# A change to a kernel

A Trainium2 kernel in raw Bass. Each change is traced through the code before it is run; then its result is given, and at the end why.

## The inputs

From the reference program:

~~~python
kernel_name = 'mk_cond_resid_d1_seqx_r2_45fdf4'
_drawn_inputs = setup_inputs
def setup_inputs(seed: int=0):
    np.random.seed(seed)
    _w = jnp.asarray
    def _rec_inputs():
        import jax
        import jax.numpy as jnp
        _rk = jax.random.key(seed)
        x = -0.000125 + 0.9999 * jax.random.normal(jax.random.fold_in(_rk, 1), (32, 512, 512), jnp.float32)
        _lenS = 512 - jax.random.randint(jax.random.fold_in(_rk, 7), (32,), 0, max(1, 512 // 4) + 1, jnp.int32)
        _lenS2 = 512 - jax.random.randint(jax.random.fold_in(_rk, 8), (32,), 0, max(1, 512 // 4) + 1, jnp.int32)
        cond_1024 = -0.00493535 + 1.00056 * jax.random.normal(jax.random.fold_in(_rk, 11), (32, 512), jnp.float32)
        return (x, cond_1024)
    x, cond_1024 = _rec_inputs()
    def _L0_cond_setup():
        import jax, jax.numpy as jnp
        import numpy as np
        import math
        N, T, D, H = (64, 256, 512, 512)
        key = jax.random.key(seed)
        k1, k2, k3, k4 = jax.random.split(key, 4)
        x = jax.random.normal(k1, (N, T, D), dtype=jnp.float32)
        h0 = jax.random.normal(k2, (N, H), dtype=jnp.float32)
        Wx = jax.random.normal(k3, (D, 4 * H), dtype=jnp.float32) / math.sqrt(D)
        Wh = jax.random.normal(k4, (H, 4 * H), dtype=jnp.float32) / math.sqrt(H)
        b = jnp.zeros((4 * H,), dtype=jnp.float32)
        return {'x': x, 'h0': h0, 'Wx': Wx, 'Wh': Wh, 'b': b}
    _L0_cond_all = _L0_cond_setup()
    _L0_cond_in = {k: v for k, v in _L0_cond_all.items() if k in ('Wx', 'Wh', 'b')}
    del _L0_cond_all
    return {'x': x, 'cond_1024': cond_1024, 'L0_cond_Wx': _L0_cond_in['Wx'], 'L0_cond_Wh': _L0_cond_in['Wh'], 'L0_cond_b': _L0_cond_in['b']}
def setup_inputs(seed=0):
    import zlib
    import numpy as np
    out = dict(_drawn_inputs(seed))
    spreads = {'L0_cond_b': (0.0, 0.1)}
    factors = {}
    for name, (base, spread) in spreads.items():
        noise = np.random.default_rng([zlib.crc32(name.encode()), seed]).standard_normal(out[name].shape)
        drawn = base * np.exp(spread * noise) if base else spread * noise
        out[name] = jnp.asarray(drawn.astype(out[name].dtype))
    for name, factor in factors.items():
        out[name] = (out[name] * factor).astype(out[name].dtype)
    return out
~~~

## The kernel

This version passes the check below.

~~~python
from contextlib import ExitStack
import concourse.bass as bass
from concourse import mybir
ALU = mybir.AluOpType
ACT = mybir.ActivationFunctionType
F32 = mybir.dt.float32
F16 = mybir.dt.float16
P = 128
GATES = 4
WSCALE = 64.0
CHUNK = 8
GROUP = 4
SLOTS = 4
BODY = 4
PLAIN = 16
PAIR0, GROUP0 = PLAIN // 2, PLAIN // GROUP
P_A11, P_S1, P_S2, P_A12, P_S3, P_S4, P_A22 = range(7)
W_B11, W_B12, W_B21, W_B22 = P_A11, 7, P_A12, P_S4
EARLY, LATE = slice(0, 3), slice(3, 7)
W_PLACE = {W_B11: (0, 0), W_B12: (0, 1), W_B21: (2, 0), W_B22: (2, 1),
           P_S3: (2, 1), P_S1: (0, 1), P_S2: (0, 0), P_A22: (2, 0)}
FORMED = tuple((n, k) for n in (P_S3, P_S1, P_S2, P_A22) for k in range(2))
FORM_AT = (None, 0, 1, 2, 2, 3, 4, 5)
CAST_AT = (3, 4, 5, 6, 7, 8, 9, 10)
REST_AT = (6, 6, 7, 8, 10, 11, 12, 14)
BIAS_AT = 9
A11, S1, S2, A21, A12, S3, S4, A22 = range(8)
F_EARLY, F_LATE = slice(0, 3), slice(4, 8)
def lstm_residual(nc, x, h0, w_x, w_h, bias, out):
    N, T, D = x.shape
    H = h0.shape[1]
    J = D // P
    assert D == H and J * N == P and w_x.shape[1] == GATES * H
    G = GATES * P
    HALF = G // 2
    B = P // 2
    RING = CHUNK * SLOTS
    CHUNKS = T // CHUNK
    assert T % CHUNK == 0 and CHUNK == 2 * GROUP and CHUNKS > SLOTS and GROUP == 4 and BODY == 4
    X_DMA = 16 * J
    UNSCALE = 1.0 / WSCALE
    x_v = [x[:, :, j * P:(j + 1) * P] for j in range(J)]
    out_v = [out[:, :, j * P:(j + 1) * P] for j in range(J)]
    w_v = [w.rearrange("(p k) c -> k p c", k=J)[k] for w in (w_x, w_h) for k in range(J)]
    with ExitStack() as ctx:
        def sb(name, shape, dt):
            return ctx.enter_context(nc.sbuf_tensor(name, shape, dt))
        def psum(name, shape, dt):
            return ctx.enter_context(nc.psum_tensor(name, shape, dt))
        def sem(name):
            return ctx.enter_context(nc.semaphore(name))
        xw_hi = sb("xw_hi", [P, 8, 2, J, HALF], F16)
        xw_lo = sb("xw_lo", [P, 8, 2, J, HALF], F16)
        hw_hi = sb("hw_hi", [P, J, J, G], F16)
        hw_lo = sb("hw_lo", [P, J, J, G], F16)
        w_raw = sb("w_raw", [P, 2 * J, GATES * H], F32)
        bias_raw = sb("bias_raw", [P, G], F32)
        bias_diff = sb("bias_diff", [P, HALF], F32)
        zeros = sb("zeros", [P, G], F16)
        x_ring = sb("x_ring", [P, RING * P], F32)
        h0_raw = sb("h0_raw", [P, P], F32)
        x_now = sb("x_now", [P, GROUP * P], F32)
        x_blocks = sb("x_blocks", [P, 2, 2, 8, B], F32)
        xT_hi = sb("xT_hi", [P, 2, 7, B], F16)
        xT_lo = sb("xT_lo", [P, 2, 7, B], F16)
        xp_hi = sb("xp_hi", [P, GROUP, J, N], F16)
        xp_lo = sb("xp_lo", [P, GROUP, J, N], F16)
        s1t1 = sb("s1t1", [P, HALF], F32)
        h_hi = sb("h_hi", [P, P], F16)
        h_lo = sb("h_lo", [P, P], F16)
        h_full = sb("h_full", [P, GROUP, P], F32)
        hT_hi = sb("hT_hi", [P, P], F16)
        hT_lo = sb("hT_lo", [P, P], F16)
        i_f = sb("i_f", [P, 2 * P], F32)
        g_gate = sb("g_gate", [P, P], F32)
        o_gate = sb("o_gate", [P, P], F32)
        c_state = sb("c_state", [P, P], F32)
        i_g = sb("i_g", [P, P], F32)
        f_c = sb("f_c", [P, P], F32)
        tanh_c = sb("tanh_c", [P, P], F32)
        if_even = [psum(f"if_even{p}", [P, G], F32) for p in range(2)]
        if_odd = [psum(f"if_odd{p}", [P, G], F32) for p in range(2)]
        og_even = psum("og_even", [P, G], F32)
        og_odd = psum("og_odd", [P, G], F32)
        s1t1_sum = psum("s1t1_sum", [P, G], F32)
        unused = psum("unused", [P, G], F32)
        w_loaded = [sem(f"w_loaded{n}") for n in range(2 * J)]
        bias_loaded = sem("bias_loaded")
        h0_loaded = sem("h0_loaded")
        x_first_loaded = sem("x_first_loaded")
        x_loaded = sem("x_loaded")
        out_stored = sem("out_stored")
        w_diff_ready = sem("w_diff_ready")
        xw_hi_ready = [sem(f"xw_hi_ready{n}") for n in range(8)]
        xw_lo_ready = [sem(f"xw_lo_ready{n}") for n in range(8)]
        hw_hi_ready = sem("hw_hi_ready")
        hw_lo_ready = sem("hw_lo_ready")
        bias_diff_ready = sem("bias_diff_ready")
        zeros_ready = sem("zeros_ready")
        banks_open = sem("banks_open")
        c_zeroed = sem("c_zeroed")
        x_now_ready = sem("x_now_ready")
        x_blocks_ready = sem("x_blocks_ready")
        xp_hi_ready = sem("xp_hi_ready")
        xp_ready = sem("xp_ready")
        plain_seeded = sem("plain_seeded")
        early_hi_ready = sem("early_hi_ready")
        early_ready = sem("early_ready")
        late_hi_ready = sem("late_hi_ready")
        late_ready = sem("late_ready")
        a11_done = sem("a11_done")
        s1_done = sem("s1_done")
        s2_done = sem("s2_done")
        s3_done = sem("s3_done")
        a22_done = sem("a22_done")
        seeded = sem("seeded")
        if_even_ready = sem("if_even_ready")
        s1t1_ready = sem("s1t1_ready")
        og_even_ready = sem("og_even_ready")
        og_odd_ready = sem("og_odd_ready")
        if_gates_ready = sem("if_gates_ready")
        og_gates_ready = sem("og_gates_ready")
        if_ready = sem("if_ready")
        g_ready = sem("g_ready")
        o_ready = sem("o_ready")
        i_g_ready = sem("i_g_ready")
        c_ready = sem("c_ready")
        tanh_c_ready = sem("tanh_c_ready")
        h_hi_ready = sem("h_hi_ready")
        h_full_ready = sem("h_full_ready")
        h_lo_ready = sem("h_lo_ready")
        hT_hi_ready = sem("hT_hi_ready")
        hT_lo_ready = sem("hT_lo_ready")
        out_ready = sem("out_ready")
        block = ctx.enter_context(nc.Block())
        def steps(engine, step, body=CHUNK, begin=0):
            with nc.Fori(begin, T // body - 1, engines=(engine,), hint_back_edge=True) as c:
                for s in range(body):
                    step(c * body + s, s, body, c)
            for s in range(body):
                step(T - body + s, s, body - 1 - s, T // body - 1)
        def blocks_count(group, n):
            if isinstance(group, int) and group < GROUP0:
                return group * 2 + min(n, 2)
            return group * 6 + (n - 4 * GROUP0)
        def ring_of(group):
            return bass.ds(group % (RING // GROUP) * (GROUP * P), GROUP * P)
        def in_ring(j, slot, first=0, count=CHUNK):
            rows = x_ring[j * N:(j + 1) * N, bass.ds(slot * (CHUNK * P) + first * P, count * P)]
            return rows.rearrange("n (t f) -> n t f", f=P)
        def load_first(engine, j):
            engine.dma_start(in_ring(j, 0, 0, GROUP), x_v[j][:, 0:GROUP, :]).then_inc(x_first_loaded, 16)
        def load_bias(engine, j):
            src = bias.rearrange("(o g f) -> o g f", o=1, g=GATES)[:, :, j * P:(j + 1) * P]
            engine.dma_start(bias_raw[j * N:(j + 1) * N, :].rearrange("p (g f) -> p g f", g=GATES),
                             src.broadcast_to([N, GATES, P])).then_inc(bias_loaded, 16)
        @block.sync
        def _(sp):
            def load_x(slot, t0):
                for j in range(J):
                    sp.dma_start(in_ring(j, slot), x_v[j][:, bass.ds(t0, CHUNK), :]).then_inc(x_loaded, 16)
            def store(slot, t0, first=0, count=CHUNK):
                for j in range(J):
                    sp.dma_start(out_v[j][:, bass.ds(t0 + first, count), :],
                                 in_ring(j, slot, first, count)).then_inc(out_stored, 16)
            def chunk(c, loads=True):
                slot, t_out, t_in = c % SLOTS, c * CHUNK, (c + SLOTS) * CHUNK
                if not isinstance(c, int):
                    slot, t_out, t_in = sp.snap(slot), sp.snap(t_out), sp.snap(t_in)
                sp.wait_ge(out_ready, c * CHUNK + CHUNK)
                store(slot, t_out)
                if loads:
                    sp.wait_ge(x_loaded, (c + SLOTS) * X_DMA)
                    sp.wait_ge(out_stored, c * X_DMA + X_DMA)
                    load_x(slot, t_in)
            for j in range(J // 2):
                load_first(sp, j)
            for j in range(J // 2):
                load_bias(sp, j)
            for n in range(2 * J):
                sp.dma_start(w_raw[:, n, :], w_v[n]).then_inc(w_loaded[n], 16)
            for j in range(J):
                sp.dma_start(in_ring(j, 0, GROUP, GROUP), x_v[j][:, GROUP:CHUNK, :]).then_inc(x_loaded, 16)
            for c in range(1, SLOTS):
                sp.wait_ge(x_loaded, c * X_DMA)
                load_x(c, c * CHUNK)
            with sp.Fori(0, CHUNKS - SLOTS) as c:
                chunk(c)
            for c in range(CHUNKS - SLOTS, CHUNKS - 1):
                chunk(c, loads=False)
            slot = (CHUNKS - 1) % SLOTS
            sp.wait_ge(out_ready, T - GROUP)
            store(slot, T - CHUNK, 0, GROUP)
            sp.wait_ge(out_ready, T - 1)
            store(slot, T - CHUNK, GROUP, GROUP - 1)
            sp.wait_ge(out_ready, T)
            sp.dma_start(out[:, T - 1, :].rearrange("n (j f) -> j n f", j=J),
                         x_ring[:, ((slot + 1) * CHUNK - 1) * P:(slot + 1) * CHUNK * P]).then_inc(out_stored, 16)
            sp.wait_ge(out_stored, (CHUNKS + 1) * X_DMA + 16)
        @block.tensor
        def _(pe):
            def product(bank, n, pair, first=0, last=6, start=False):
                for g in range(first, last):
                    part, k = divmod(g, 2)
                    x_part, w_part = ((xT_hi, xw_hi), (xT_hi, xw_lo), (xT_lo, xw_hi))[part]
                    for j in range(J):
                        mm = nc.tensor.matmul(bank[j * N:(j + 1) * N, 0:HALF], x_part[:, pair, n, k * N:(k + 1) * N],
                                              w_part[:, n, k, j, :], start=start and g == 0, stop=False,
                                              skip_group_check=True)
                return mm
            def recur_add(bank, half, hT, w, k):
                for j in range(J):
                    mm = nc.tensor.matmul(bank[j * N:(j + 1) * N, 0:HALF], hT[:, k * N:(k + 1) * N],
                                          w[:, k, j, half * HALF:(half + 1) * HALF],
                                          start=False, stop=False, skip_group_check=True)
                return mm
            def plain_add(bank, part, half, w, slot, k):
                n = ((W_B11, W_B12), (W_B21, W_B22))[k // 2][half]
                for j in range(J):
                    nc.tensor.matmul(bank[j * N:(j + 1) * N, 0:HALF], part[:, slot, k, :], w[:, n, k % 2, j, :],
                                     start=False, stop=False, skip_group_check=True)
            def banks_of(s):
                return (if_odd[s // 2 % 2], og_odd) if s % 2 else (if_even[s // 2 % 2], og_even)
            def plain(t, s):
                banks = banks_of(s)
                now = t + 1 if isinstance(t, int) else pe.snap(t + 1)
                pe.wait_ge(plain_seeded, now)
                pe.wait_ge(xp_ready, now)
                for half in range(2):
                    for part, w in ((xp_hi, xw_hi), (xp_hi, xw_lo), (xp_lo, xw_hi)):
                        for k in range(J):
                            plain_add(banks[half], part, half, w, s % GROUP, k)
            def keep_going():
                for _ in range(3):
                    for j in range(J):
                        nc.tensor.matmul(unused[j * N:(j + 1) * N, :], zeros[:, 0:N], zeros[:, :],
                                         start=True, stop=True)
            def first_step():
                banks = (if_even[0], og_even)
                pe.wait_ge(plain_seeded, 1)
                pe.wait_ge(xp_ready, 1)
                for k in range(J):
                    for half in range(2):
                        n = ((W_B11, W_B12), (W_B21, W_B22))[k // 2][half]
                        pe.wait_ge(xw_hi_ready[n], k % 2 + 1)
                        plain_add(banks[half], xp_hi, half, xw_hi, 0, k)
                        plain_add(banks[half], xp_lo, half, xw_hi, 0, k)
                        pe.wait_ge(xw_lo_ready[n], k % 2 + 1)
                        plain_add(banks[half], xp_hi, half, xw_lo, 0, k)
                    keep_going()
                pe.wait_ge(hT_lo_ready, 1)
                for k in range(J):
                    pe.wait_ge(hw_hi_ready, (k + 1) * J)
                    for half in range(2):
                        recur_add(banks[half], half, hT_hi, hw_hi, k)
                        recur_add(banks[half], half, hT_lo, hw_hi, k)
                    if k == J - 1:
                        keep_going()
                    pe.wait_ge(hw_lo_ready, k + 1)
                    for half in range(2):
                        mm = recur_add(banks[half], half, hT_hi, hw_lo, k)
                        if k == J - 1:
                            mm.then_inc((if_gates_ready, og_gates_ready)[half], 1)
                    if k < J - 1:
                        keep_going()
            def recur(t, s):
                now = t + 1 if isinstance(t, int) else pe.snap(t + 1)
                banks = banks_of(s)
                pe.wait_ge(hT_hi_ready, now)
                for half in range(2):
                    for w in (hw_hi, hw_lo):
                        for k in range(J):
                            recur_add(banks[half], half, hT_hi, w, k)
                    if not half:
                        pe.wait_ge(hT_lo_ready, now)
                    for k in range(J):
                        mm = recur_add(banks[half], half, hT_lo, hw_hi, k)
                    mm.then_inc((if_gates_ready, og_gates_ready)[half], 1)
            def open_pair(q, p):
                pe.wait_ge(seeded, q + (1 - PAIR0))
                pe.wait_ge(early_ready, q + (1 - PAIR0))
                product(if_odd[p], P_A11, p).then_inc(a11_done, 1)
            def middle(q, p):
                if isinstance(q, int) and q == PAIR0:
                    pe.wait_ge(xw_lo_ready[P_S1], 2)
                    pe.wait_ge(xw_lo_ready[P_S2], 2)
                else:
                    pe.wait_ge(s1t1_ready, q - PAIR0)
                product(s1t1_sum, P_S1, p, start=True).then_inc(s1_done, 1)
                pe.wait_ge(if_even_ready, q + (1 - PAIR0))
                product(if_odd[p], P_S2, p).then_inc(s2_done, 1)
                pe.wait_ge(late_ready, q + (1 - PAIR0))
                product(if_even[p], P_A12, p, last=3)
            def close_even(q, p):
                if isinstance(q, int) and q == PAIR0:
                    pe.wait_ge(xw_lo_ready[P_S3], 2)
                pe.wait_ge(og_even_ready, q + (1 - PAIR0))
                product(if_odd[p], P_S3, p).then_inc(s3_done, 1)
                product(if_even[p], P_A12, p, first=3)
                product(og_even, P_S4, p)
            def close_odd(q, p):
                pe.wait_ge(og_odd_ready, q + (1 - PAIR0))
                product(if_odd[p], P_A22, p).then_inc(a22_done, 1)
            def step(t, s, left, c, plain_steps=0):
                q, p = c * (BODY // 2) + s // 2, s // 2 % 2
                if isinstance(t, int) and t == 0:
                    first_step()
                else:
                    recur(t, s)
                if plain_steps > 1:
                    plain(t + 1, (s + 1) % BODY)
                if s % 2 == 0:
                    if left >= 3 and plain_steps <= 2:
                        middle(q + 1, 1 - p)
                    if plain_steps <= 0:
                        close_odd(q, p)
                else:
                    if left >= 2 and plain_steps <= 1:
                        close_even(q + 1, 1 - p)
                    if left >= 4 and plain_steps <= 3:
                        open_pair(q + 2, p)
            pe.wait_ge(zeros_ready, 1)
            for bank in (*if_even, *if_odd, og_even, og_odd):
                mm = nc.tensor.matmul(bank[:, :], zeros[:, 0:P], zeros[:, :], start=True, stop=True)
            mm.then_inc(banks_open, 1)
            for t in range(BODY):
                step(t, t, BODY, 0, PLAIN - t)
            with nc.Fori(1, PLAIN // BODY - 1, engines=(mybir.EngineType.PE,), hint_back_edge=True) as c:
                for s in range(BODY):
                    step(c * BODY + s, s, BODY, c, PLAIN)
            for t in range(PLAIN - BODY, PLAIN):
                step(t, t % BODY, BODY, t // BODY, PLAIN - t)
            pe.wait_ge(xw_lo_ready[P_A22], 2)
            steps(mybir.EngineType.PE, step, BODY, begin=PLAIN // BODY)
        @block.scalar
        def _(act):
            def seed(p):
                nc.scalar.activation(if_odd[p][:, 0:HALF], bias_raw[:, 0:HALF], ACT.Copy,
                                     scale=WSCALE).then_inc(seeded, 1)
            def seed_plain(t):
                i_f_bank, og_bank = (if_odd[t // 2 % 2], og_odd) if t % 2 else (if_even[t // 2 % 2], og_even)
                nc.scalar.activation(i_f_bank[:, 0:HALF], bias_raw[:, 0:HALF], ACT.Copy, scale=WSCALE)
                nc.scalar.activation(og_bank[:, 0:HALF], bias_raw[:, HALF:G], ACT.Copy,
                                     scale=WSCALE).then_inc(plain_seeded, 1)
            def copy_even(q, p):
                act.wait_ge(a11_done, q + (1 - PAIR0))
                nc.scalar.activation(if_even[p][:, 0:HALF], if_odd[p][:, 0:HALF], ACT.Copy).then_inc(if_even_ready, 1)
            def copy_x(group):
                nc.scalar.activation(x_now[:, :], x_ring[:, ring_of(group)], ACT.Copy).then_inc(x_now_ready, 1)
            def cast_plain(t):
                act.wait_ge(x_blocks_ready, blocks_count(t // GROUP, 2))
                first = (A11, A21)[t % 2]
                nc.scalar.activation(xp_hi[:, t % GROUP, :, :].rearrange("p (h k) e -> p h (k e)", h=2),
                                     x_blocks[:, t // GROUP % 2, t // 2 % 2, first:first + 5:4, :],
                                     ACT.Copy).then_inc(xp_hi_ready, 1)
            def cast_early(group, pair):
                act.wait_ge(x_blocks_ready, blocks_count(group, 6))
                nc.scalar.activation(xT_hi[:, pair % 2, EARLY, :], x_blocks[:, pair // 2 % 2, pair % 2, F_EARLY, :],
                                     ACT.Copy).then_inc(early_hi_ready, 1)
            def cast_late(group, pair):
                act.wait_ge(x_blocks_ready, blocks_count(group, 6))
                nc.scalar.activation(xT_hi[:, pair % 2, LATE, :], x_blocks[:, pair // 2 % 2, pair % 2, F_LATE, :],
                                     ACT.Copy).then_inc(late_hi_ready, 1)
            def step(t, s, left, c):
                q, r = c * (CHUNK // 2) + s // 2, s // 2
                plain_steps = PLAIN - t if isinstance(t, int) else 0
                i_f_bank, og_bank = (if_odd[r % 2], og_odd) if s % 2 else (if_even[r % 2], og_even)
                act.wait_ge(if_gates_ready, t + 1)
                nc.scalar.activation(i_f[:, :], i_f_bank[:, 0:2 * P], ACT.Sigmoid,
                                     scale=UNSCALE).then_inc(if_ready, 1)
                act.wait_ge(og_gates_ready, t + 1)
                nc.scalar.activation(g_gate[:, :], og_bank[:, P:2 * P], ACT.Tanh,
                                     scale=UNSCALE).then_inc(g_ready, 1)
                nc.scalar.activation(o_gate[:, :], og_bank[:, 0:P], ACT.Sigmoid,
                                     scale=UNSCALE).then_inc(o_ready, 1)
                if s % 2 and left >= 4 and plain_steps <= 3:
                    act.wait_ge(if_ready, t + 1)
                    seed(r % 2)
                act.wait_ge(c_ready, t + 1)
                nc.scalar.activation(tanh_c[:, :], c_state[:, :], ACT.Tanh).then_inc(tanh_c_ready, 1)
                if plain_steps > 2:
                    act.wait_ge(o_ready, t + 1)
                    seed_plain(t + 2)
                if plain_steps > GROUP:
                    cast_plain(t + GROUP)
                if s % 2:
                    if left >= 4 and plain_steps <= 3:
                        copy_even(q + 2, r % 2)
                    if left >= 6 and plain_steps <= 5:
                        cast_early(c * 2 + (s + 5) // GROUP, r + 3)
                if s % GROUP == 0 and left >= CHUNK:
                    if s == 0:
                        act.wait_ge(x_loaded, (c + 2) * X_DMA)
                    act.wait_ge(x_blocks_ready, blocks_count(c * 2 + s // GROUP + 1, 6))
                    copy_x(c * 2 + s // GROUP + 2)
                if s % 2 == 0 and left >= 5 and plain_steps <= 4:
                    if plain_steps <= 0:
                        act.wait_ge(a22_done, q + (1 - PAIR0))
                    cast_late(c * 2 + (s + 4) // GROUP, r + 2)
                for piece, (n, k) in enumerate(FORMED):
                    if plain_steps > 0 and CAST_AT[piece] == t:
                        act.wait_ge(w_diff_ready, piece + 1)
                        split_x_hi(n, *W_PLACE[n], k)
            def split_hi(src, dst):
                return nc.scalar.activation(dst, src, ACT.Copy, scale=WSCALE)
            def split_x_hi(n, k0, gates, k):
                split_hi(w_raw[:, k0 + k, gates * HALF * J:(gates + 1) * HALF * J]
                         .rearrange("p (g j f) -> p g j f", g=2, j=J),
                         xw_hi[:, n, k, :, :].rearrange("p j (g f) -> p g j f", g=2)).then_inc(xw_hi_ready[n], 1)
            def split_h_hi(k):
                src = w_raw[:, J + k, :].rearrange("p (g j f) -> p j g f", g=GATES, j=J)
                dst = hw_hi[:, k, :, :].rearrange("p j (g f) -> p j g f", g=GATES)
                for j in range(J):
                    split_hi(src[:, j, :, :], dst[:, j, :, :]).then_inc(hw_hi_ready, 1)
            for j in range(J // 2, J):
                load_first(act, j)
            for j in range(J // 2, J):
                load_bias(act, j)
            act.dma_start(h0_raw[:, :], h0.rearrange("n (j f) -> j n f", j=J)).then_inc(h0_loaded, 16)
            act.preload_act_table_set("sigmoid_and_others")
            act.wait_ge(x_first_loaded, X_DMA)
            copy_x(0)
            cast_plain(0)
            act.wait_ge(bias_loaded, 16 * J)
            act.wait_ge(banks_open, 1)
            seed_plain(0)
            for k in range(J):
                act.wait_ge(w_loaded[k], 16)
                for n in ((W_B11, W_B12), (W_B21, W_B22))[k // 2]:
                    split_x_hi(n, *W_PLACE[n], k % 2)
                if k == 1:
                    for t in range(1, GROUP):
                        cast_plain(t)
                if k == 2:
                    seed_plain(1)
            for k in range(J):
                act.wait_ge(w_loaded[J + k], 16)
                split_h_hi(k)
            act.wait_ge(x_loaded, X_DMA)
            act.wait_ge(x_blocks_ready, 2)
            copy_x(1)
            for t in range(PLAIN):
                step(t, t % CHUNK, CHUNK, t // CHUNK)
            steps(mybir.EngineType.Activation, step, begin=PLAIN // CHUNK)
        @block.vector
        def _(dve):
            def transpose_h(ready, part, to, done, count):
                dve.wait_ge(ready, count)
                nc.vector.transpose(to[:, :].rearrange("p (k e) -> p k e", k=J),
                                    part[:, :].rearrange("p (e k) -> p k e", k=J)).then_inc(done, 1)
            def transpose_x(group, g, odd):
                dve.wait_ge(x_now_ready, group + 1)
                src = x_now[:, :].rearrange("p (q s e k) -> p q s k e", q=2, s=2, k=J)
                first = (A11, A21)[odd]
                dst = x_blocks[:, g % 2, :, first:first + 5:4, :]
                nc.vector.transpose(dst, src[:, :, odd, :, :]).then_inc(x_blocks_ready, 1)
            def combine(group, g, to, a, b, op, after):
                blocks = x_blocks[:, g % 2, :, :, :]
                dve.wait_ge(x_blocks_ready, blocks_count(group, after))
                nc.vector.tensor_tensor(blocks[:, :, to, :], blocks[:, :, a, :], blocks[:, :, b, :],
                                        op).then_inc(x_blocks_ready, 1)
            def combine_first(group, g):
                combine(group, g, S1, A21, A22, ALU.add, 2)
                combine(group, g, S3, A11, A21, ALU.subtract, 2)
            def combine_rest(group, g):
                combine(group, g, S2, S1, A11, ALU.subtract, 3)
                combine(group, g, S4, A12, S2, ALU.subtract, 5)
            def rest_plain(t):
                dve.wait_ge(xp_hi_ready, t + 1)
                first = (A11, A21)[t % 2]
                lo, hi = [a[:, t % GROUP, :, :].rearrange("p (h k) e -> p h (k e)", h=2) for a in (xp_lo, xp_hi)]
                nc.vector.tensor_tensor(lo, x_blocks[:, t // GROUP % 2, t // 2 % 2, first:first + 5:4, :], hi,
                                        ALU.subtract).then_inc(xp_ready, 1)
            def rest_early(q, pair):
                dve.wait_ge(early_hi_ready, q + (1 - PAIR0))
                nc.vector.tensor_tensor(xT_lo[:, pair % 2, EARLY, :], x_blocks[:, pair // 2 % 2, pair % 2, F_EARLY, :],
                                        xT_hi[:, pair % 2, EARLY, :], ALU.subtract).then_inc(early_ready, 1)
            def rest_late(q, pair):
                dve.wait_ge(late_hi_ready, q + (1 - PAIR0))
                nc.vector.tensor_tensor(xT_lo[:, pair % 2, LATE, :], x_blocks[:, pair // 2 % 2, pair % 2, F_LATE, :],
                                        xT_hi[:, pair % 2, LATE, :], ALU.subtract).then_inc(late_ready, 1)
            def take_s1t1(q):
                if isinstance(q, int) and q == PAIR0:
                    dve.wait_ge(bias_diff_ready, 2)
                dve.wait_ge(s1_done, q + (1 - PAIR0))
                nc.vector.tensor_tensor(s1t1[:, :], s1t1_sum[:, 0:HALF], bias_diff[:, :],
                                        ALU.add).then_inc(s1t1_ready, 1)
            def fill_og_even(q, p):
                dve.wait_ge(s2_done, q + (1 - PAIR0))
                dve.wait_ge(s1t1_ready, q + (1 - PAIR0))
                nc.vector.tensor_tensor(og_even[:, 0:HALF], if_odd[p][:, 0:HALF], s1t1[:, :],
                                        ALU.add).then_inc(og_even_ready, 1)
            def fill_og_odd(q, p):
                dve.wait_ge(s3_done, q + (1 - PAIR0))
                nc.vector.tensor_tensor(og_odd[:, 0:HALF], if_odd[p][:, 0:HALF], s1t1[:, :],
                                        ALU.add).then_inc(og_odd_ready, 1)
            def add_out(group, first, count):
                ring = x_ring[:, bass.ds(group % (RING // GROUP) * (GROUP * P) + first * P, count * P)]
                nc.vector.tensor_tensor(ring, ring, h_full[:, first:first + count, :].rearrange("p r f -> p (r f)"),
                                        ALU.add).then_inc(out_ready, count)
            def step(t, s, left, c):
                q, r, group = c * (CHUNK // 2) + s // 2, s // 2, c * 2 + s // GROUP
                now = t + 1 if isinstance(t, int) else dve.snap(t + 1)
                h_now = h_full[:, s % GROUP, :]
                plain_steps = PLAIN - t if isinstance(t, int) else 0
                dve.wait_ge(if_ready, now)
                nc.vector.tensor_tensor(f_c[:, :], i_f[:, P:2 * P], c_state[:, :], ALU.mult)
                dve.wait_ge(g_ready, now)
                nc.vector.tensor_tensor(i_g[:, :], i_f[:, 0:P], g_gate[:, :], ALU.mult).then_inc(i_g_ready, 1)
                dve.wait_ge(i_g_ready, now)
                nc.vector.tensor_tensor(c_state[:, :], i_g[:, :], f_c[:, :], ALU.add).then_inc(c_ready, 1)
                if s % 2 == 0 and left >= 3 and plain_steps <= 2:
                    take_s1t1(q + 1)
                if s % 2 and left >= 2 and plain_steps <= 1:
                    dve.wait_ge(o_ready, now)
                    fill_og_odd(q + 1, (r + 1) % 2)
                dve.wait_ge(tanh_c_ready, now)
                if left:
                    nc.vector.tensor_tensor(h_hi[:, :], o_gate[:, :], tanh_c[:, :],
                                            ALU.mult).then_inc(h_hi_ready, 1)
                    transpose_h(h_hi_ready, h_hi, hT_hi, hT_hi_ready, t + 2)
                nc.vector.tensor_tensor(h_now, o_gate[:, :], tanh_c[:, :], ALU.mult).then_inc(h_full_ready, 1)
                dve.wait_ge(h_full_ready, now)
                if left:
                    nc.vector.tensor_tensor(h_lo[:, :], h_now, h_hi[:, :], ALU.subtract).then_inc(h_lo_ready, 1)
                    transpose_h(h_lo_ready, h_lo, hT_lo, hT_lo_ready, t + 2)
                if s % 2 == 0:
                    if left >= 3 and plain_steps <= 2:
                        fill_og_even(q + 1, (r + 1) % 2)
                    if left >= 5 and plain_steps <= 4:
                        rest_late(q + 2, r + 2)
                elif left >= 6 and plain_steps <= 5:
                    rest_early(q + 3, r + 3)
                if plain_steps > GROUP:
                    rest_plain(t + GROUP)
                if left >= CHUNK:
                    ahead, g = group + 2, s // GROUP
                    whole = not isinstance(ahead, int) or ahead >= GROUP0
                    if s % GROUP == 0:
                        transpose_x(ahead, g, 0)
                    if s % GROUP == 1:
                        transpose_x(ahead, g, 1)
                    if s % GROUP == 1 and whole:
                        combine_first(ahead, g)
                    if s % GROUP == 2 and whole:
                        combine_rest(ahead, g)
                if left == 1:
                    add_out(group, 0, GROUP - 1)
                elif left == 0:
                    add_out(group, GROUP - 1, 1)
                elif s % GROUP == GROUP - 1:
                    add_out(group, 0, GROUP)
                if plain_steps > 0 and t == BIAS_AT:
                    form_bias()
                for piece, (n, k) in enumerate(FORMED):
                    if plain_steps > 0 and FORM_AT[piece] == t:
                        form(n, k)
                    if plain_steps > 0 and REST_AT[piece] == t:
                        split_x_lo(n, *W_PLACE[n], k)
            def form_bias():
                dve.wait_ge(bias_loaded, 16 * J)
                nc.vector.tensor_tensor(bias_diff[:, :], bias_raw[:, HALF:G], bias_raw[:, 0:HALF],
                                        ALU.subtract).then_inc(bias_diff_ready, 1)
                dve.wait_ge(bias_diff_ready, 1)
                nc.vector.tensor_scalar(out=bias_diff[:, :], in0=bias_diff[:, :], scalar1=WSCALE, scalar2=None,
                                        op0=ALU.mult).then_inc(bias_diff_ready, 1)
            def form(n, k):
                k0, gates = W_PLACE[n]
                place = raw(k0 + k, gates)
                a, b, op, was, formed = {P_S3: (place, raw(k, 1), ALU.subtract, W_B22, 0),
                                         P_S1: (place, raw(k, 0), ALU.subtract, W_B12, k + 1),
                                         P_S2: (raw(2 + k, 1), place, ALU.add, W_B11, 2 + k + 1),
                                         P_A22: (place, raw(k, 0), ALU.subtract, W_B21, 4 + k + 1)}[n]
                dve.wait_ge(xw_hi_ready[was], k + 1)
                dve.wait_ge(xw_lo_ready[was], k + 1)
                if formed:
                    dve.wait_ge(w_diff_ready, formed)
                nc.vector.tensor_tensor(place, a, b, op).then_inc(w_diff_ready, 1)
            def split_lo(src, hi, lo):
                return nc.vector.scalar_tensor_tensor(out=lo, in0=src, scalar=WSCALE, in1=hi,
                                                      op0=ALU.mult, op1=ALU.subtract)
            def split_x_lo(n, k0, gates, k):
                dve.wait_ge(xw_hi_ready[n], k + 1)
                src = w_raw[:, k0 + k, :].rearrange("p (g j f) -> p g j f", g=GATES, j=J)
                hi = xw_hi[:, n, k, :, :].rearrange("p j (g f) -> p g j f", g=2)
                lo = xw_lo[:, n, k, :, :].rearrange("p j (g f) -> p g j f", g=2)
                for g in range(2):
                    v = split_lo(src[:, 2 * gates + g, :, :], hi[:, g, :, :], lo[:, g, :, :])
                v.then_inc(xw_lo_ready[n], 1)
            def split_h_lo(k):
                src = w_raw[:, J + k, :].rearrange("p (g j f) -> p j g f", g=GATES, j=J)
                hi = hw_hi[:, k, :, :].rearrange("p j (g f) -> p j g f", g=GATES)
                lo = hw_lo[:, k, :, :].rearrange("p j (g f) -> p j g f", g=GATES)
                for j in range(J):
                    dve.wait_ge(hw_hi_ready, k * J + j + 1)
                    v = split_lo(src[:, j, :, :], hi[:, j, :, :], lo[:, j, :, :])
                v.then_inc(hw_lo_ready, 1)
            def raw(k, gates):
                return w_raw[:, k, gates * HALF * J:(gates + 1) * HALF * J]
            nc.vector.memset(zeros[:, :], 0.0).then_inc(zeros_ready, 1)
            nc.vector.memset(c_state[:, :], 0.0).then_inc(c_zeroed, 1)
            transpose_x(0, 0, 0)
            transpose_x(0, 0, 1)
            rest_plain(0)
            for k in range(J):
                for n in ((W_B11, W_B12), (W_B21, W_B22))[k // 2]:
                    split_x_lo(n, *W_PLACE[n], k % 2)
                if k == 1:
                    dve.wait_ge(h0_loaded, 16)
                    nc.vector.tensor_copy(h_hi[:, :], h0_raw[:, :]).then_inc(h_hi_ready, 1)
                    transpose_h(h_hi_ready, h_hi, hT_hi, hT_hi_ready, 1)
                    nc.vector.tensor_tensor(h_lo[:, :], h0_raw[:, :], h_hi[:, :],
                                            ALU.subtract).then_inc(h_lo_ready, 1)
                    transpose_h(h_lo_ready, h_lo, hT_lo, hT_lo_ready, 1)
                if k == 2:
                    for t in range(1, GROUP):
                        rest_plain(t)
            for k in range(J):
                split_h_lo(k)
                if k == 0:
                    form(*FORMED[0])
            transpose_x(1, 1, 0)
            transpose_x(1, 1, 1)
            dve.wait_ge(c_zeroed, 1)
            for t in range(PLAIN):
                step(t, t % CHUNK, CHUNK, t // CHUNK)
            steps(mybir.EngineType.DVE, step, begin=PLAIN // CHUNK)
_INS = ['x', 'cond_1024', 'L0_cond_Wx', 'L0_cond_Wh', 'L0_cond_b']
def kernel(**inputs):
    import numpy as _np
    import concourse.bacc as _bacc
    from concourse import mybir as _mybir
    from concourse.bass_utils import run_bass_kernel_spmd as _run
    nc = _bacc.Bacc("TRN2", target_bir_lowering=False, num_devices=1)
    arrays, args = {}, []
    for name in _INS:
        a = _np.ascontiguousarray(inputs[name])
        arrays[f"in_{name}_dram"] = a
        args.append(nc.dram_tensor(f"in_{name}_dram", a.shape, _mybir.dt.from_np(a.dtype), kind="ExternalInput").ap())
    o = nc.dram_tensor("out_0_dram", inputs['x'].shape, _mybir.dt.float32, kind="ExternalOutput").ap()
    lstm_residual(nc, *args, o)
    r = _run(nc, [arrays], core_ids=[0])
    return r.results[0]["out_0_dram"]
~~~

## The check

Each version is built for the chip and then run in the instruction-level simulator with its race detector on. The run must end, and the outputs must be finite and agree with the reference within bounds. A version can fail by a data race, a semaphore race, a deadlock, NaN or inf, wrong values, a read of memory that it has not written, or a refusal by the build. The simulator fills memory that was never written with NaN and refuses most reads of bytes that still belong to an earlier tile.

## Change 1, to the kernel above

~~~diff
--- before.py
+++ after.py
@@ -20,10 +20,10 @@
 W_PLACE = {W_B11: (0, 0), W_B12: (0, 1), W_B21: (2, 0), W_B22: (2, 1),
            P_S3: (2, 1), P_S1: (0, 1), P_S2: (0, 0), P_A22: (2, 0)}
 FORMED = tuple((n, k) for n in (P_S3, P_S1, P_S2, P_A22) for k in range(2))
-FORM_AT = (None, 0, 1, 2, 2, 3, 4, 5)
+FORM_AT = (0, 1, 2, 2, 3, 4, 5, 6)
 CAST_AT = (3, 4, 5, 6, 7, 8, 9, 10)
-REST_AT = (6, 6, 7, 8, 10, 11, 12, 14)
-BIAS_AT = 9
+REST_AT = (6, 7, 8, 9, 10, 11, 12, 14)
+BIAS_AT = 13
 A11, S1, S2, A21, A12, S3, S4, A22 = range(8)
 F_EARLY, F_LATE = slice(0, 3), slice(4, 8)
 def lstm_residual(nc, x, h0, w_x, w_h, bias, out):
@@ -83,8 +83,10 @@
         og_even = psum("og_even", [P, G], F32)
         og_odd = psum("og_odd", [P, G], F32)
         s1t1_sum = psum("s1t1_sum", [P, G], F32)
-        unused = psum("unused", [P, G], F32)
+        plain_even = psum("plain_even", [P, G], F32)
+        plain_odd = if_even[1]
         w_loaded = [sem(f"w_loaded{n}") for n in range(2 * J)]
+        w_half_loaded = sem("w_half_loaded")
         bias_loaded = sem("bias_loaded")
         h0_loaded = sem("h0_loaded")
         x_first_loaded = sem("x_first_loaded")
@@ -118,6 +120,7 @@
         s1t1_ready = sem("s1t1_ready")
         og_even_ready = sem("og_even_ready")
         og_odd_ready = sem("og_odd_ready")
+        plain_gates_ready = sem("plain_gates_ready")
         if_gates_ready = sem("if_gates_ready")
         og_gates_ready = sem("og_gates_ready")
         if_ready = sem("if_ready")
@@ -177,7 +180,10 @@
                 load_first(sp, j)
             for j in range(J // 2):
                 load_bias(sp, j)
-            for n in range(2 * J):
+            for gates in range(2):
+                cols = slice(gates * HALF * J, (gates + 1) * HALF * J)
+                sp.dma_start(w_raw[:, 0, cols], w_v[0][:, cols]).then_inc((w_half_loaded, w_loaded[0])[gates], 16)
+            for n in range(1, 2 * J):
                 sp.dma_start(w_raw[:, n, :], w_v[n]).then_inc(w_loaded[n], 16)
             for j in range(J):
                 sp.dma_start(in_ring(j, 0, GROUP, GROUP), x_v[j][:, GROUP:CHUNK, :]).then_inc(x_loaded, 16)
@@ -214,55 +220,67 @@
                                           w[:, k, j, half * HALF:(half + 1) * HALF],
                                           start=False, stop=False, skip_group_check=True)
                 return mm
-            def plain_add(bank, part, half, w, slot, k):
-                n = ((W_B11, W_B12), (W_B21, W_B22))[k // 2][half]
+            def plain_bank(s):
+                return plain_odd if s % 2 else plain_even
+            def plain_add(bank, part, halves, w, slot, k):
+                first, last = ((W_B11, W_B12), (W_B21, W_B22))[k // 2]
+                blocks = slice(first, last + 1, last - first) if len(halves) == 2 else (first, last)[halves[0]]
+                cols = slice(halves[0] * HALF, (halves[-1] + 1) * HALF)
                 for j in range(J):
-                    nc.tensor.matmul(bank[j * N:(j + 1) * N, 0:HALF], part[:, slot, k, :], w[:, n, k % 2, j, :],
+                    nc.tensor.matmul(bank[j * N:(j + 1) * N, cols], part[:, slot, k, :], w[:, blocks, k % 2, j, :],
                                      start=False, stop=False, skip_group_check=True)
             def banks_of(s):
                 return (if_odd[s // 2 % 2], og_odd) if s % 2 else (if_even[s // 2 % 2], og_even)
-            def plain(t, s):
-                banks = banks_of(s)
-                now = t + 1 if isinstance(t, int) else pe.snap(t + 1)
-                pe.wait_ge(plain_seeded, now)
-                pe.wait_ge(xp_ready, now)
-                for half in range(2):
-                    for part, w in ((xp_hi, xw_hi), (xp_hi, xw_lo), (xp_lo, xw_hi)):
-                        for k in range(J):
-                            plain_add(banks[half], part, half, w, s % GROUP, k)
+            def plain(t):
+                pe.wait_ge(plain_seeded, t + 1)
+                pe.wait_ge(xp_ready, t + 1)
+                for part, w in ((xp_hi, xw_hi), (xp_hi, xw_lo), (xp_lo, xw_hi)):
+                    for k in range(J):
+                        plain_add(plain_bank(t), part, (0, 1), w, t % GROUP, k)
+            def plain_recur_add(bank, hT, w, k):
+                for j in range(J):
+                    mm = nc.tensor.matmul(bank[j * N:(j + 1) * N, :], hT[:, k * N:(k + 1) * N], w[:, k, j, :],
+                                          start=False, stop=False, skip_group_check=True)
+                return mm
+            def plain_recur(t):
+                pe.wait_ge(hT_hi_ready, t + 1)
+                for w in (hw_hi, hw_lo):
+                    for k in range(J):
+                        plain_recur_add(plain_bank(t), hT_hi, w, k)
+                pe.wait_ge(hT_lo_ready, t + 1)
+                for k in range(J):
+                    mm = plain_recur_add(plain_bank(t), hT_lo, hw_hi, k)
+                mm.then_inc(plain_gates_ready, 1)
             def keep_going():
                 for _ in range(3):
                     for j in range(J):
-                        nc.tensor.matmul(unused[j * N:(j + 1) * N, :], zeros[:, 0:N], zeros[:, :],
+                        nc.tensor.matmul(s1t1_sum[j * N:(j + 1) * N, :], zeros[:, 0:N], zeros[:, :],
                                          start=True, stop=True)
             def first_step():
-                banks = (if_even[0], og_even)
+                bank = plain_even
                 pe.wait_ge(plain_seeded, 1)
                 pe.wait_ge(xp_ready, 1)
                 for k in range(J):
                     for half in range(2):
                         n = ((W_B11, W_B12), (W_B21, W_B22))[k // 2][half]
                         pe.wait_ge(xw_hi_ready[n], k % 2 + 1)
-                        plain_add(banks[half], xp_hi, half, xw_hi, 0, k)
-                        plain_add(banks[half], xp_lo, half, xw_hi, 0, k)
+                        plain_add(bank, xp_hi, (half,), xw_hi, 0, k)
+                        plain_add(bank, xp_lo, (half,), xw_hi, 0, k)
                         pe.wait_ge(xw_lo_ready[n], k % 2 + 1)
-                        plain_add(banks[half], xp_hi, half, xw_lo, 0, k)
+                        plain_add(bank, xp_hi, (half,), xw_lo, 0, k)
                     keep_going()
                 pe.wait_ge(hT_lo_ready, 1)
                 for k in range(J):
                     pe.wait_ge(hw_hi_ready, (k + 1) * J)
-                    for half in range(2):
-                        recur_add(banks[half], half, hT_hi, hw_hi, k)
-                        recur_add(banks[half], half, hT_lo, hw_hi, k)
+                    plain_recur_add(bank, hT_hi, hw_hi, k)
+                    plain_recur_add(bank, hT_lo, hw_hi, k)
                     if k == J - 1:
                         keep_going()
                     pe.wait_ge(hw_lo_ready, k + 1)
-                    for half in range(2):
-                        mm = recur_add(banks[half], half, hT_hi, hw_lo, k)
-                        if k == J - 1:
-                            mm.then_inc((if_gates_ready, og_gates_ready)[half], 1)
+                    mm = plain_recur_add(bank, hT_hi, hw_lo, k)
                     if k < J - 1:
                         keep_going()
+                mm.then_inc(plain_gates_ready, 1)
             def recur(t, s):
                 now = t + 1 if isinstance(t, int) else pe.snap(t + 1)
                 banks = banks_of(s)
@@ -303,12 +321,14 @@
                 product(if_odd[p], P_A22, p).then_inc(a22_done, 1)
             def step(t, s, left, c, plain_steps=0):
                 q, p = c * (BODY // 2) + s // 2, s // 2 % 2
-                if isinstance(t, int) and t == 0:
+                if plain_steps <= 0:
+                    recur(t, s)
+                elif t == 0:
                     first_step()
                 else:
-                    recur(t, s)
+                    plain_recur(t)
                 if plain_steps > 1:
-                    plain(t + 1, (s + 1) % BODY)
+                    plain(t + 1)
                 if s % 2 == 0:
                     if left >= 3 and plain_steps <= 2:
                         middle(q + 1, 1 - p)
@@ -320,15 +340,10 @@
                     if left >= 4 and plain_steps <= 3:
                         open_pair(q + 2, p)
             pe.wait_ge(zeros_ready, 1)
-            for bank in (*if_even, *if_odd, og_even, og_odd):
+            for bank in (plain_even, *if_even, *if_odd, og_even, og_odd):
                 mm = nc.tensor.matmul(bank[:, :], zeros[:, 0:P], zeros[:, :], start=True, stop=True)
             mm.then_inc(banks_open, 1)
-            for t in range(BODY):
-                step(t, t, BODY, 0, PLAIN - t)
-            with nc.Fori(1, PLAIN // BODY - 1, engines=(mybir.EngineType.PE,), hint_back_edge=True) as c:
-                for s in range(BODY):
-                    step(c * BODY + s, s, BODY, c, PLAIN)
-            for t in range(PLAIN - BODY, PLAIN):
+            for t in range(PLAIN):
                 step(t, t % BODY, BODY, t // BODY, PLAIN - t)
             pe.wait_ge(xw_lo_ready[P_A22], 2)
             steps(mybir.EngineType.PE, step, BODY, begin=PLAIN // BODY)
@@ -338,9 +353,7 @@
                 nc.scalar.activation(if_odd[p][:, 0:HALF], bias_raw[:, 0:HALF], ACT.Copy,
                                      scale=WSCALE).then_inc(seeded, 1)
             def seed_plain(t):
-                i_f_bank, og_bank = (if_odd[t // 2 % 2], og_odd) if t % 2 else (if_even[t // 2 % 2], og_even)
-                nc.scalar.activation(i_f_bank[:, 0:HALF], bias_raw[:, 0:HALF], ACT.Copy, scale=WSCALE)
-                nc.scalar.activation(og_bank[:, 0:HALF], bias_raw[:, HALF:G], ACT.Copy,
+                nc.scalar.activation((plain_odd if t % 2 else plain_even)[:, :], bias_raw[:, :], ACT.Copy,
                                      scale=WSCALE).then_inc(plain_seeded, 1)
             def copy_even(q, p):
                 act.wait_ge(a11_done, q + (1 - PAIR0))
@@ -365,10 +378,16 @@
                 q, r = c * (CHUNK // 2) + s // 2, s // 2
                 plain_steps = PLAIN - t if isinstance(t, int) else 0
                 i_f_bank, og_bank = (if_odd[r % 2], og_odd) if s % 2 else (if_even[r % 2], og_even)
-                act.wait_ge(if_gates_ready, t + 1)
+                if plain_steps > 0:
+                    i_f_bank = plain_odd if s % 2 else plain_even
+                    og_bank = i_f_bank[:, HALF:G]
+                    act.wait_ge(plain_gates_ready, t + 1)
+                else:
+                    act.wait_ge(if_gates_ready, t + (1 - PLAIN))
                 nc.scalar.activation(i_f[:, :], i_f_bank[:, 0:2 * P], ACT.Sigmoid,
                                      scale=UNSCALE).then_inc(if_ready, 1)
-                act.wait_ge(og_gates_ready, t + 1)
+                if plain_steps <= 0:
+                    act.wait_ge(og_gates_ready, t + (1 - PLAIN))
                 nc.scalar.activation(g_gate[:, :], og_bank[:, P:2 * P], ACT.Tanh,
                                      scale=UNSCALE).then_inc(g_ready, 1)
                 nc.scalar.activation(o_gate[:, :], og_bank[:, 0:P], ACT.Sigmoid,
@@ -385,6 +404,8 @@
                     cast_plain(t + GROUP)
                 if s % 2:
                     if left >= 4 and plain_steps <= 3:
+                        if plain_steps == 1:
+                            act.wait_ge(o_ready, PLAIN)
                         copy_even(q + 2, r % 2)
                     if left >= 6 and plain_steps <= 5:
                         cast_early(c * 2 + (s + 5) // GROUP, r + 3)
@@ -414,23 +435,21 @@
                     split_hi(src[:, j, :, :], dst[:, j, :, :]).then_inc(hw_hi_ready, 1)
             for j in range(J // 2, J):
                 load_first(act, j)
+            act.dma_start(h0_raw[:, :], h0.rearrange("n (j f) -> j n f", j=J)).then_inc(h0_loaded, 16)
             for j in range(J // 2, J):
                 load_bias(act, j)
-            act.dma_start(h0_raw[:, :], h0.rearrange("n (j f) -> j n f", j=J)).then_inc(h0_loaded, 16)
             act.preload_act_table_set("sigmoid_and_others")
             act.wait_ge(x_first_loaded, X_DMA)
             copy_x(0)
-            cast_plain(0)
+            for t in range(GROUP):
+                cast_plain(t)
             act.wait_ge(bias_loaded, 16 * J)
             act.wait_ge(banks_open, 1)
             seed_plain(0)
             for k in range(J):
-                act.wait_ge(w_loaded[k], 16)
                 for n in ((W_B11, W_B12), (W_B21, W_B22))[k // 2]:
+                    act.wait_ge(w_half_loaded if n == W_B11 and k == 0 else w_loaded[k], 16)
                     split_x_hi(n, *W_PLACE[n], k % 2)
-                if k == 1:
-                    for t in range(1, GROUP):
-                        cast_plain(t)
                 if k == 2:
                     seed_plain(1)
             for k in range(J):
@@ -601,24 +620,18 @@
             nc.vector.memset(c_state[:, :], 0.0).then_inc(c_zeroed, 1)
             transpose_x(0, 0, 0)
             transpose_x(0, 0, 1)
-            rest_plain(0)
+            for t in range(GROUP):
+                rest_plain(t)
+            dve.wait_ge(h0_loaded, 16)
+            nc.vector.tensor_copy(h_hi[:, :], h0_raw[:, :]).then_inc(h_hi_ready, 1)
+            transpose_h(h_hi_ready, h_hi, hT_hi, hT_hi_ready, 1)
+            nc.vector.tensor_tensor(h_lo[:, :], h0_raw[:, :], h_hi[:, :], ALU.subtract).then_inc(h_lo_ready, 1)
+            transpose_h(h_lo_ready, h_lo, hT_lo, hT_lo_ready, 1)
             for k in range(J):
                 for n in ((W_B11, W_B12), (W_B21, W_B22))[k // 2]:
                     split_x_lo(n, *W_PLACE[n], k % 2)
-                if k == 1:
-                    dve.wait_ge(h0_loaded, 16)
-                    nc.vector.tensor_copy(h_hi[:, :], h0_raw[:, :]).then_inc(h_hi_ready, 1)
-                    transpose_h(h_hi_ready, h_hi, hT_hi, hT_hi_ready, 1)
-                    nc.vector.tensor_tensor(h_lo[:, :], h0_raw[:, :], h_hi[:, :],
-                                            ALU.subtract).then_inc(h_lo_ready, 1)
-                    transpose_h(h_lo_ready, h_lo, hT_lo, hT_lo_ready, 1)
-                if k == 2:
-                    for t in range(1, GROUP):
-                        rest_plain(t)
             for k in range(J):
                 split_h_lo(k)
-                if k == 0:
-                    form(*FORMED[0])
             transpose_x(1, 1, 0)
             transpose_x(1, 1, 1)
             dve.wait_ge(c_zeroed, 1)
~~~

### Trace

1. The diff, in order.
   - `FORM_AT`, `REST_AT`, `BIAS_AT`: DVE steps for weight pieces and `bias_diff`.
   - PSUM: `unused` goes, `plain_even` comes, and `plain_odd` aliases `if_even[1]`.
   - New semaphores: `w_half_loaded`, `plain_gates_ready`.
   - SP: `w_raw[:, 0, :]` arrives in two DMAs.
   - PE: `plain_add`, `plain`, `plain_recur_add`, `plain_recur`, `keep_going` (now on `s1t1_sum`), `first_step`, the dispatch in `step`, the opening list, and 16 unrolled plain steps.
   - ACT: `seed_plain` covers one bank, gate waits are rebased, an `o_ready` wait precedes `copy_even`, and the prologue is reordered.
   - DVE: prologue reordered, `form(*FORMED[0])` removed there.

2. Constants: N=32, J=4, G=512, HALF=256, PAIR0=8, GROUP0=4. PSUM holds 4 + 2 + 1 + 1 = 8 tensors of 2 KiB per partition, which is exactly the eight banks.

3. Weight forming. `FORMED` is S3, S1, S2, A22, two pieces each. Forms run at 0,1,2,2,3,4,5,6, casts at 3 to 10, rests at 6,7,8,9,10,11,12,14. Piece 0: form 0, cast 3, rest 6. Piece 4: 3, 7, 10. Piece 7: 6, 10, 14. Each cast waits `w_diff_ready, piece + 1`, and forms still run in piece order, so the counts name the right pieces. Is the removed prologue form missed? S3 k=0 now comes from `FORM_AT[0] = 0`, three steps before its cast. Is any source overwritten early? S1 rewrites raw(k,1), which S3 read; it waits `formed` = k+1. S2 rewrites raw(k,0) after waiting 2+k+1, and A22 waits 4+k+1. The original halves are protected by the `xw_hi_ready[was]` and `xw_lo_ready[was]` waits. No formed place is rewritten before its rest.

4. Consumers. PE at t=14 runs `middle(8, 0)` and waits for S1 and S2 at 2; their rests end at 9 and 11. At t=15 `close_even` waits for S3, done at 7. A22 is done at 14, before the wait following t=15. `form_bias` ends DVE step 13, and `take_s1t1(8)` in DVE step 14 waits `bias_diff_ready, 2`. No wait points forward.

5. The split load. `cols` is 0:1024, then 1024:2048. `W_PLACE[W_B11]` = (0,0), so its k=0 cast reads 0:1024 behind `w_half_loaded`. W_B12 is (0,1), reads 1024:2048, and waits `w_loaded[0]`, incremented by the second DMA. Each semaphore has one DMA of 16, so full arrival is what is awaited; the Trainium skill's page on DMA says only the full 16 means that the data landed. For k=1 both casts wait `w_loaded[1]`. DVE reads of w_raw follow `xw_hi_ready`, so they inherit these waits.

6. The wide moving operand. k=0,1: `slice(0, 8, 7)` gives blocks 0 and 7, W_B11 and W_B12. k=2,3: `slice(3, 6, 2)` gives 3 and 5, W_B21 and W_B22. The block step is at most 7*2048 = 14336 elements. `w[:, blocks, k % 2, j, :]` is [128, 2, 256], 512 columns against an output of [32, 512], one full bank. Order is W_B?1 to columns 0:256 and W_B?2 to 256:512, as the two half banks had before. The moving operand has one more dimension than the output; element counts agree and the 512-column limit is met. Whether the builder also compares shapes is not printed. The single-half form takes an integer block and 256 columns. `plain_recur_add` uses `w[:, k, j, :]`, 512 columns, i,f first, then o,g.

7. Accumulation bits. The opening loop lists `plain_even` and both `if_even` banks, writing zeros with start=True over all 512 columns and all partitions, so bits are set in each. `banks_open` rides the last matmul, and PE completes in order. ACT seeding leaves the bits set, so `start=False` matmuls add onto the seed. `s1t1_sum` is not in the list, but `product(s1t1_sum, P_S1, p, start=True)` starts each quadrant (j*32) itself. Does `keep_going` spoil it? It runs only in `first_step`, with start=True, long before t=14, on the same in-order engine, and DVE first reads that bank after `s1_done`.

8. Plain bank rotation. t=0: `seed_plain(0)` makes `plain_seeded` 1; PE fills `plain_even` and increments `plain_gates_ready` to 1 after its last matmul; ACT waits t+1 = 1 and reads 0:256, then 256:512. `og_bank = i_f_bank[:, HALF:G]`, so `[:, P:2*P]` is bank columns 384:512 (g) and `[:, 0:P]` is 256:384 (o). Meanwhile PE runs `plain(1)` in `plain_odd`, another bank. ACT then waits `o_ready, 1` and writes `seed_plain(2)` into `plain_even`; PE's `plain(2)` waits `plain_seeded, 3`. Middle, t=7: bank `plain_odd`, `seed_plain(9)` follows `o_ready, 8`. Last: `seed_plain(15)` at t=13, `plain(15)` at PE step 14. Could PE touch a bank under ACT's read? Its next writes there wait for the seed that follows the read.

9. The alias at the handover. `if_even[1]` is `plain_odd` until ACT step 15 has read it. Pair 9 is its first pipeline user: `copy_even(9, 1)` at t=15, where `plain_steps == 1` adds `act.wait_ge(o_ready, PLAIN)`. o_ready = 16 means that step 15's last gate read finished. It also waits `a11_done, 2`, which PE reaches after `plain_recur(15)`. PE's next use, `middle(9, 1)` at t=16, waits `if_even_ready, 2`. Pair 8's `copy_even(8, 0)` at t=13 writes `if_even[0]`, which the plain steps no longer use. This closes without a collision.

10. Handover waits for deadlock. PE 13: `plain(14)` needs `plain_seeded` 15, set in ACT step 12; `open_pair(8, 0)` needs `seeded` 1 from ACT step 13, issued before ACT awaits `c_ready`. ACT's `copy_even(8)` then awaits `a11_done` 1. PE 14's `middle` awaits `if_even_ready` 1. PE 15 `close_even` awaits `og_even_ready`, from DVE step 14. The chain only moves forward.

11. Rebased counts. From t=16 only `recur` increments `if_gates_ready` and `og_gates_ready`. ACT at t=16 waits 16 + 1 - 16 = 1; at t=511, 496, and PE has made 496 increments. PE's loop passes plain_steps=0, so `recur` is chosen; `elif t == 0` is reached only with an integer t. Unrolling passes PLAIN - t at t=4..11, which is 12..5, above every threshold that opens the pipeline.

12. Prologues. DVE's two transposes bring `x_blocks_ready` to 2; ACT's four `cast_plain` calls wait for 2; DVE's `rest_plain(t)` waits `xp_hi_ready, t + 1`. xp has four slots, so t=0..3 do not overlap. Slot reuse: `cast_plain(t + 4)` follows `plain_gates_ready, t + 1`, hence PE's reads of xp slot t. `x_blocks` slot 0 is rewritten in DVE step 0, after `rest_plain(3)` awaited all four casts. The h0 part keeps its waits: `h_hi_ready, 1` stands between writing h_hi and its reads, including the h_lo subtraction. ACT issues h0's DMA before any wait. PE opens banks independently of these, so `banks_open` cannot stall.

13. hT reuse: DVE overwrites hT_hi only after tanh of the same step, which follows `plain_gates_ready` on the last hT_lo matmul, so all plain reads of hT have ended.

14. Weighing: no fault found. The riskiest access is `copy_even(9, 1)` writing the aliased bank, closed by `act.wait_ge(o_ready, PLAIN)`. What remains is the builder's handling of the [128, 2, 256] moving operand against a flat output, whose sizes agree. The forecast is a pass.

Verdict before the run: it passes the check (chance of passing: 88 in 100).

### Result

The version passed the check. It also gave the right result on a Trainium2 chip.

## Why change 1 passed

A near version failed with a semaphore race:

~~~text
SemaphoreRace: Activation (I-3516) waits for semaphore $100 w_loaded0 >= 16, which can be met by SP (I-56) (incremented it to 16) and also by SP (I-57) (incremented it to 32): on hardware the wait may pass after either.
~~~

From that version to this one:

~~~diff
--- before.py
+++ after.py
@@ -87,4 +87,5 @@
         plain_odd = if_even[1]
         w_loaded = [sem(f"w_loaded{n}") for n in range(2 * J)]
+        w_half_loaded = sem("w_half_loaded")
         bias_loaded = sem("bias_loaded")
         h0_loaded = sem("h0_loaded")
@@ -182,5 +183,5 @@
             for gates in range(2):
                 cols = slice(gates * HALF * J, (gates + 1) * HALF * J)
-                sp.dma_start(w_raw[:, 0, cols], w_v[0][:, cols]).then_inc(w_loaded[0], 16)
+                sp.dma_start(w_raw[:, 0, cols], w_v[0][:, cols]).then_inc((w_half_loaded, w_loaded[0])[gates], 16)
             for n in range(1, 2 * J):
                 sp.dma_start(w_raw[:, n, :], w_v[n]).then_inc(w_loaded[n], 16)
@@ -447,9 +448,6 @@
             seed_plain(0)
             for k in range(J):
-                for half, n in enumerate(((W_B11, W_B12), (W_B21, W_B22))[k // 2]):
-                    if k:
-                        act.wait_ge(w_loaded[k], 16)
-                    else:
-                        act.wait_ge(w_loaded[0], 16 * (half + 1))
+                for n in ((W_B11, W_B12), (W_B21, W_B22))[k // 2]:
+                    act.wait_ge(w_half_loaded if n == W_B11 and k == 0 else w_loaded[k], 16)
                     split_x_hi(n, *W_PLACE[n], k % 2)
                 if k == 2:
~~~

The easiest place to break is the split load of `w_raw[:, 0, :]`. Two DMAs now fill its halves, and the first cast, W_B11 at k=0, starts after only one of them. Here `.then_inc((w_half_loaded, w_loaded[0])[gates], 16)` gives each half its own semaphore. The cast waits `w_half_loaded if n == W_B11 and k == 0 else w_loaded[k]`, so 16 can only mean that columns 0:1024 have landed. W_B12 reads 1024:2048 behind `w_loaded[0]`.

The near version put both halves on `w_loaded[0]` and waited `16 * (half + 1)`. Its message names that pair: the Activation wait `w_loaded0 >= 16` can be met by SP I-56 or by I-57. The rule comes from the message, and the Trainium skill's DMA page agrees: two DMAs in flight on one semaphore can fill each other's count, so each needs its own when a wait is to count only one of them.

The other new hazard is `plain_odd = if_even[1]`. `act.wait_ge(o_ready, PLAIN)` puts the last plain gate read before `copy_even(9, 1)`. What happens without that wait was not run.

The trace in hindsight. The forecast was right. Step 5 closed the place where the near version broke: one DMA of 16 per semaphore, and each cast behind its own half. Step 14 ranked the aliased bank as riskiest, and step 9 had closed that too. Step 13 is false for t=0: "`plain_gates_ready` on the last hT_lo matmul". In `first_step` the increment rides `mm = plain_recur_add(bank, hT_hi, hw_lo, k)` at k=3; the hT_lo matmuls precede it, and PE completes in order, so the conclusion stands. The doubt left in steps 6 and 14, the [128, 2, 256] moving operand against a 512-column output, is settled: the build took it, and the run on the chip was right.

To carry over. When one load is split so that a consumer can start on its first part, check that each part in flight that a wait counts alone has its own semaphore and that every reader waits on the one for its columns or inherits that wait. When a bank gains a second name, check that the last read under one name precedes the first write under the other.
